# A change to a kernel

A Trainium2 kernel in raw Bass. Each change is traced through the code before it is run; then its result is given, and at the end why.

## The inputs

From the reference program:

~~~python
kernel_name = 'mk_recurrent_d2_jaxref_r4_41cfc6'
~~~

The reference program's inputs, by name, type and shape:

~~~text
L0_attn_x: float32 [4, 1024, 256]
L0_attn_qkv_w: float32 [256, 768]
L0_attn_qkv_b: float32 [768]
L0_attn_proj_w: float32 [256, 256]
L0_attn_proj_b: float32 [256]
L0_attn_rel_bias: float32 [127, 16]
L0_ffn_w_router: float32 [256, 32]
L0_ffn_w_gate: float32 [32, 256, 256]
L0_ffn_w_up: float32 [32, 256, 256]
L0_ffn_w_down: float32 [32, 256, 256]
L1_attn_Wq: float32 [256, 256]
L1_attn_bq: float32 [256]
L1_attn_Wk: float32 [256, 256]
L1_attn_bk: float32 [256]
L1_attn_Wv: float32 [256, 256]
L1_attn_bv: float32 [256]
L1_ffn_Wg: float32 [256, 8]
L1_ffn_bg: float32 [8]
L1_ffn_W1: float32 [8, 256, 1024]
L1_ffn_b1: float32 [8, 1024]
L1_ffn_W2: float32 [8, 1024, 256]
L1_ffn_b2: float32 [8, 256]
~~~

## The kernel

This version passes the check below. Parts that the changes do not touch are left out, as marked.

~~~python
import numpy as np
import concourse.bass as bass
from concourse import mybir
F32 = mybir.dt.float32
I32 = mybir.dt.int32
ALU = mybir.AluOpType
ACT = mybir.ActivationFunctionType
AX = mybir.AxisListType
P = 128
BATCH, SEQ, D = 4, 1024, 256
T = BATCH * SEQ
NT = T // P
KD = D // P
LN_EPS = 1e-5
HEADS, WIN = 16, 64
HD = D // HEADS
PAIRS = HEADS // 2
E0, F0 = 32, 256
CAP = -(-5 * T // (4 * E0))
SLOTS0 = E0 * CAP
E1, F1, TOPK = 8, 1024, 2
PAIR_SLOTS, SINGLE_SLOTS, PAIRS_BEFORE = T * TOPK // (2 * P), E1, 18
MIXED = range(PAIRS_BEFORE, PAIRS_BEFORE + SINGLE_SLOTS)
SLOT_TILES = [2] * PAIRS_BEFORE + [1, 2] * SINGLE_SLOTS + [2] * (PAIR_SLOTS - MIXED.stop)
SLOT_AT = [*range(0, 2 * MIXED.start, 2), *[at for n in MIXED for at in (2 * PAIR_SLOTS + n - MIXED.start, 2 * n)],
           *range(2 * MIXED.stop, 2 * PAIR_SLOTS, 2)]
NSLOT = len(SLOT_TILES)
# ... lines 28 to 31 left out
UNIT_EPS, TOPK_EPS = 1e-8, 1e-8
CONST_COLS = {}
def constants():
    p = np.arange(P)
    parts = [
# ... lines 37 to 41 left out
        ("iota0", np.tile(np.arange(E0), (P, 1))),
        ("iota0_low", np.tile(np.arange(E0) - E0, (P, 1))),
        ("iota1_low", np.tile(np.arange(E1) - E1, (P, 1))),
        ("token", (np.arange(NT) * P)[None, :] + p[:, None] + 1),
        ("row_no", np.tile(np.arange(P), (P, 1))),
        ("row_aside", 3 * T + 1 + np.arange(TILES1)[None, :] % 2 * P + p[:, None]),
        ("slot_start", np.tile(np.array(SLOT_AT) * P, (P, 1))),
# ... lines 49 to 64 left out
CONSTS = constants()
class Waits:
    def __init__(self, engine):
        self.engine, self.seen = engine, {}
    def wait_ge(self, sem, value):
        if self.seen.get(sem, 0) < value:
            self.engine.wait_ge(sem, value)
            self.seen[sem] = value
class Count:
    def __init__(self):
        self.n = 0
    def step(self):
        self.n += 1
        return 1
class Use:
    def __init__(self, bank, before, filled, emptied):
        self.bank, self.before, self.filled, self.emptied = bank, before, filled, emptied
class Banks:
    def __init__(self):
        self.fills, self.frees, self.use = [0] * 8, [0] * 8, {}
    def take(self, item, bank, frees=1):
        before = self.frees[bank]
        self.fills[bank] += 1
        self.frees[bank] += frees
        self.use[item] = Use(bank, before, self.fills[bank], self.frees[bank])
GT = 4 * CAP // P
GROUP = 4
UNITS, UW, UT, SR, PR0, STEPS = NT // 2, 4, 2 * P, 2, 3, 2 * NT
FIRST_TILES = 7
RR, TILES0, ROWS_AT_ONCE = 4, SLOTS0 // P, 8
FIRST_EXPERT_STEP = 8
POOL_STEPS = [*range(9), *range(50, STEPS)]
QUARTERS = NT // 4
def schedule0(banks):
    plan, turns = [], {"misc": 0, "gu": 0}
    def bank_of(kind):
        turns[kind] += 1
        return {"misc": (2, 3), "gu": (4, 5)}[kind][turns[kind] % 2]
    def add(what, *at):
        item = (what, *at)
        plan.append(item)
        if what in ("q", "v", "pturn", "oturn", "proj", "rows", "down"):
            banks.take(item, bank_of("misc"))
        elif what == "k":
            banks.take(item, bank_of("misc"), 2)
        elif what == "gu":
            banks.take(item, bank_of("gu"))
        elif what == "score":
            banks.take(item, at[0] % 2)
        elif what == "pv":
            banks.take((*item, 0), 6)
            banks.take((*item, 1), 7)
        elif what == "turn":
            layer, g = at
            for t in range(g, g + 8, 2):
                banks.take(("turn", layer, t // 2), (4, 5)[(t // 2) % 2])
        elif what == "logits0" and at[0] in (8, 24):
            banks.take(("logits0", at[0] // 16), 6 + at[0] // 16)
        elif what == "route0_count":
            for i in range(2):
                banks.take(("before0", i), 4 + i)
                banks.take(("total0", i), 6 + i)
        elif what == "route0_sum":
            banks.take(item, 4)
        elif what == "fold":
            for n in range(3):
                for c in range(KD):
                    banks.take(("wf", n, c), c)
            banks.take(("bf",), 2)
        elif what == "route1":
            banks.take(item, 4)
    def routing():
        for what in ("best", "hot", "count", "put", "rows", "sum", "known", "get", "gate"):
            add(f"route0_{what}")
            yield
# ... lines 140 to 192 left out
    def advance(generator, n=1):
        return [next(generator, generator) for _ in range(n)][-1] is generator
    route, ffn, combine = routing(), experts(), combination()
    def turned(g):
        add("turn", 0, g)
        add("logits0", g)
# ... lines 199 to 231 left out
    for _ in combine:
        pass
    return plan
CH = 2 * P
CHUNKS, PER_BATCH = T // CH, SEQ // CH
QQ, KK, VV = 0, 1, 2
HR, FIRST_H_BANK = 3, 2
WR = 3
XR = 4
YR = 6
ROW_PARTS = range(4), range(4, 2 * NT // ROWS_AT_ONCE)
ROW_GROUPS = [(k, t) for t in range(0, NT, ROWS_AT_ONCE) for k in range(TOPK)]
DX = D + E1
XS_AT = CHUNKS + 1
IN_ORDER = NSLOT - 7
PASS_AT_ONCE = 2
STORE_AT = IN_ORDER + QUARTERS // PASS_AT_ONCE + 1
FR, SR1, PR1 = 5, 2, 3
NO_ROW = 2 * T
def schedule1(banks):
    plan, turns = [], {"spectra": 0}
    def add(what, *at):
        item = (what, *at)
        plan.append(item)
        if what == "spectra":
            for n in (KK, VV, QQ):
                turns["spectra"] += 1
                banks.take(("spectra", at[0], n), turns["spectra"] % 2)
        elif what == "nyq_count":
            banks.take(("nyq_upto",), 2)
            banks.take(("nyq_total",), 3)
        elif what == "route1_count":
            banks.take(("before1",), 4)
            banks.take(("total1",), 5)
        elif what == "nyq_turn":
            banks.take(item, 6)
        elif what == "inverse" or item == ("rows_of", 0):
            banks.take(item, 7)
        elif what == "xg_turn":
            banks.take(item, 6)
        elif what == "w1":
            if at[0] == 0:
                for c in range(HR):
                    banks.take((*item, c), FIRST_H_BANK + c)
        elif what == "w2":
            banks.take(item, 5)
# ... lines 278 to 296 left out
    add("nyq_turn")
    add("spectra", 2)
    add("bind", 0)
    add("magnitudes", 1)
    add("route1_rest")
    add("xg_turn", 0)
    unstored = list(range(IN_ORDER, NSLOT))
    def passes(n):
        return range(QUARTERS)[PASS_AT_ONCE * (n - IN_ORDER):][:PASS_AT_ONCE] if n >= IN_ORDER else ()
    for n in range(NSLOT):
        ch = n + 1
        if n + XR - 1 < NSLOT:
            add("load_rows1", n + XR - 1)
# ... lines 310 to 333 left out
        for q in passes(n - 1):
            add("store_pass", q)
        if n + WR < NSLOT:
            add("load_weights", n + WR)
        if XS_AT <= n < XS_AT + 2 * QUARTERS and n < IN_ORDER:
            add("load_xs", *divmod(n - XS_AT, 2))
        if n >= STORE_AT:
            for _ in range(3):
                if unstored[0] < n:
                    add("store_final", unstored.pop(0))
    add("final", NSLOT - 1)
    for n in unstored:
        add("store_final", n)
    add("last")
    return plan
def build(nc, a, out):
    top, SBUF_END = [16512], 229344
    def place(name, shape, dtype=F32):
        size = 4
        for n in shape[1:]:
            size *= n
        t = nc.alloc_sbuf_tensor_at(name, list(shape), dtype, offset=top[0])
        top[0] += -(-size // 32) * 32
        assert top[0] <= SBUF_END, (name, top[0])
        return t
    def dram(name, shape):
        return nc.dram_tensor(name, shape, F32, kind="Internal").ap()
    signal = nc.alloc_semaphore
    PS = nc.alloc_psum_tensor("PS", [P, 8, 512], F32)
# ... lines 363 to 376 left out
    xn_view = xn_dram.rearrange("(t p) d -> p t d", p=P)
# ... lines 378 to 380 left out
    C = {n: const[:, lo:hi] for n, (lo, hi) in CONST_COLS.items()}
# ... lines 382 to 387 left out
    out_to = place("out_to", [P, TILES1], I32)
# ... lines 389 to 393 left out
    NB = D + 1
    RN = E1 + 3
# ... lines 396 to 402 left out
    X = place("X", [P, NT, D])
    xn_base = top[0]
    XN = place("XN", [P, NT, D])
    after_xn = top[0]
    XT = place("XT", [P, NT // 2, KD, 2 * P])
    s_base = top[0]
    S = place("S", [P, NT, D])
# ... lines 410 to 437 left out
    KB = place("KB", [P, KD, UW, 4, WIN])
    VW = 2 * HD + 1
    VB = place("VB", [P, 2, 2, PAIRS, 2, VW])
# ... lines 441 to 444 left out
    PT = place("PT", [P, 2, KD, 4, P])
    after_pt = top[0]
    inv_sum = place("inv_sum", [P, KD, 4, 2])
    O = place("O", [P, 2, PAIRS, HD])
    OT = place("OT", [P, 2, P])
# ... lines 450 to 473 left out
    sc1 = place("sc1", [P, NT, E1])
    prob1 = place("prob1", [P, NT, E1])
    tmp1 = place("tmp1", [P, NT, E1])
    hot1 = place("hot1", [P, TOPK, NT, E1])
# ... lines 478 to 492 left out
    owner = place("owner", [P, 2, NSLOT, E1])
    owner_f = place("owner_f", [P, 2, NSLOT])
    in_singles = place("in_singles", [P, NSLOT])
    slot_f = place("slot_f", [P, TOPK, NT])
    slot1 = place("slot1", [P, TOPK, NT], I32)
    weight1 = place("weight1", [P, TOPK, NT])
    weight_of = place("weight_of", [P, 2, NT, E1])
    tile_i = place("tile_i", [P, TOPK, NT], I32)
    tile_f = place("tile_f", [P, TOPK, NT])
    in_tile = place("in_tile", [P, TOPK, NT])
    hot_tile = place("hot_tile", [P, 2, ROWS_AT_ONCE, TILES1])
    hot_row = place("hot_row", [P, 2, ROWS_AT_ONCE, P])
    row_v = place("row_v", [P, TILES1])
# ... lines 506 to 521 left out
    Z = place("Z", [P, 3, 3, 2, CH])
    SQ = place("SQ", [P, 2, 3, 2, CH])
    MAG = place("MAG", [P, 3, 3, CH])
    PR = place("PR", [P, 2, 4, CH])
    RUN = place("RUN", [P, 2, 2, CH])
    U = place("U", [P, 2, 2, CH])
    s1 = place("s1", [P, 2, 2, D])
    KF = KF1
    top[0] = persistent_top
    WE = place("WE", [P, WR, WEXP])
# ... lines 532 to 534 left out
    b1 = [WE[:, i, KD * F1 + KF * D:KD * F1 + KF * D + KF] for i in range(WR)]
    b2 = [WE[:, i, WEXP - D:WEXP] for i in range(WR)]
    top[0] = persistent_top + -(-4 * WR * WEXP // 32) * 32
    xg = [place(f"xg{i}", [P, 2, DX]) for i in range(XR - 1)]
    xgT = place("xgT", [P, 2, KD, 2 * P])
    chosen = place("chosen", [P, NSLOT, E1])
    part_w = place("part_w", [P, 2, 2, E1])
    slot_w = place("slot_w", [P, 2, 2])
    assert top[0] <= after_xn
    top[0] = s_base
    hT = place("hT", [P, 2, KF, 2 * P])
    y1 = place("y1", [P, YR, 2, D])
    xg.append(place(f"xg{XR - 1}", [P, 2, DX]))
    assert top[0] <= work
# ... lines 549 to 551 left out
    top[0] = work
    xs += [place(f"xs{q}", [P, 2, 4, D]) for q in range(QUARTERS // 2, QUARTERS)]
    sums_of = place("sums_of", [P, PR1, 4, D])
    gate_of = place("gate_of", [P, 4, D])
    xs_of = place("xs_of", [P, SR1, 2, 3 * D])
    fin = place("fin", [P, FR, 2, D])
    const_in = signal("const_in")
    x_in = [signal(f"x{q}_in") for q in range(QUARTERS)]
    filled = signal("pool_filled")
    router0_in, qkv_w_in, attn_in = signal("router0_in"), signal("qkv_w_in"), signal("attn_in")
    router1_in, dft_in = signal("router1_in"), signal("dft_in")
    wn_in = [signal(f"wn{n}_in") for n in range(3)]
    ln_stat, ln_aggr, ln_var = signal("ln_stat"), signal("ln_aggr"), signal("ln_var")
# ... lines 565 to 586 left out
    def wait_layer0_end(w):
        u = use["proj", NT - 1]
        w.wait_ge(free[u.bank], u.emptied)
        for i in range(2):
            w.wait_ge(y0_out[i], 16 * E0)
# ... lines 592 to 596 left out
    weight1_ready, owner_ready = signal("weight1_ready"), signal("owner_ready")
# ... lines 598 to 607 left out
    sums_zeroed, weights_saved = signal("sums_zeroed"), signal("weights_saved")
    weight_step, chosen_ready, slot_w_step, y_biased, y_summed = (signal("weight_step"), signal("chosen_ready"),
                                                                  signal("slot_w_step"), signal("y_biased"), signal("y_summed"))
    gated_pass, gate_step, pass_ready, pass_stored = (signal("gated_pass"), signal("gate_step"), signal("pass_ready"),
                                                      signal("pass_stored"))
    xs_of_in = [signal(f"xs_of{i}_in") for i in range(SR1)]
    gated_fin, fin_step, fin_ready = signal("gated_fin"), signal("fin_step"), signal("fin_ready")
    stored = [signal(f"stored{i}") for i in range(FR)]
    def wait_x_free(w):
        w.wait_ge(x1_saved, 16 * QUARTERS)
        w.wait_ge(xn_saved, 16 * (NT // 8))
        last = use["turn", 1, NT // 2 - 1]
        w.wait_ge(full[last.bank], last.filled)
    def wait_rows_known(w):
        w.wait_ge(rows_ready, 3)
        w.wait_ge(weights_saved, 16)
        w.wait_ge(chosen_ready, 1)
    def wait_attn1_end(w):
        for i in range(2):
            w.wait_ge(s1_saved[i], 16 * (CHUNKS // 2))
        w.wait_ge(ran, 2 * CHUNKS)
        w.wait_ge(summed, 2 * CHUNKS)
    def wait_sums(w, n):
        w.wait_ge(y1_out, 16 * sum(SLOT_TILES[:n + 1]))
    def tensor(e):
        w = Waits(e)
        def fill_from(u):
            w.wait_ge(free[u.bank], u.before)
        def emptied(item):
            w.wait_ge(free[use[item].bank], use[item].emptied)
        def turn(layer, g):
            w.wait_ge(const_in, 16)
            for pair in range(g // 2, g // 2 + 4):
                u = use["turn", layer, pair]
                fill_from(u)
                out_v = PS[:, u.bank, :].rearrange("p (k n) -> p k n", k=KD)
                for k in range(KD):
                    for j in range(2):
                        w.wait_ge(ln_xn, NT * layer + 2 * pair + j + 1)
                        m = e.transpose(out_v[:, k, j * P:(j + 1) * P], XN[:, 2 * pair + j, k * P:(k + 1) * P], ident)
                m.then_inc(full[u.bank], 1)
# ... lines 649 to 918 left out
    def vector(e):
        w = Waits(e)
        step, nyq_n, inv_n, bind_n = Count(), Count(), Count(), Count()
        def filled_by(u):
            w.wait_ge(full[u.bank], u.filled)
# ... lines 924 to 949 left out
        def over_experts(v, n_e):
            return v.unsqueeze(2).to_broadcast([P, NT, n_e])
        def over_tiles(v, n_e):
            return v.unsqueeze(1).to_broadcast([P, NT, n_e])
        def routed():
            w.wait_ge(route, step.n)
        def first_best(scores, best, iota_low, n_e, tmp, hot, first):
            routed()
            e.tensor_tensor(tmp, scores, over_experts(best, n_e), ALU.is_equal).then_inc(route, step.step())
            routed()
            e.scalar_tensor_tensor(out=tmp, in0=tmp, scalar=-float(n_e), in1=over_tiles(iota_low, n_e), op0=ALU.mult,
                                   op1=ALU.add).then_inc(route, step.step())
            routed()
            e.tensor_reduce(first, tmp, AX.X, ALU.min).then_inc(route, step.step())
            routed()
            e.tensor_scalar(first, first, float(n_e), None, ALU.add).then_inc(route, step.step())
            routed()
            return e.tensor_tensor(hot, over_tiles(iota_low, n_e), over_experts(first, n_e), ALU.is_equal)
        def make_reset(reset):
            e.memset(reset, 1.0).then_inc(route, step.step())
            routed()
            e.memset(reset[:, :, 0:1], 0.0).then_inc(reset_ready, 1)
# ... lines 972 to 1207 left out
        def nyq_done():
            w.wait_ge(nyq_step, nyq_n.n)
        def inv_done():
            w.wait_ge(inv_step, inv_n.n)
        for what, *at in plan1:
# ... lines 1213 to 1282 left out
            elif what == "route1_slots":
# ... lines 1284 to 1286 left out
                routed()
                e.tensor_scalar(count_f[:, :], count_f[:, :], float(P - 1), None, ALU.add).then_inc(route, step.step())
                routed()
                e.tensor_copy(count_i[:, :], count_f[:, :]).then_inc(route, step.step())
# ... lines 1291 to 1303 left out
                e.tensor_scalar(singles[:, :], rows_end[:, 0, E1 - 1:E1], float(PAIR_SLOTS * 2 * P), None,
                                ALU.max).then_inc(route, step.step())
                routed()
                e.tensor_scalar(rows_end[:, 1, :], rows_end[:, 1, :], singles[:, 0:1], None, ALU.add).then_inc(
# ... lines 1308 to 1312 left out
                e.tensor_tensor(rows_base[:, 1, :], rows_base[:, 1, :], rows_end[:, 0, :], ALU.subtract).then_inc(
                    route, step.step())
                e.tensor_tensor(later1[:, :, :], tmp1[:, :, :], over_tiles(whole, E1), ALU.is_ge).then_inc(
                    route, step.step())
                routed()
                e.tensor_tensor(later1[:, :, :], later1[:, :, :], over_tiles(rows_base[:, 1, :], E1), ALU.mult).then_inc(
                    route, step.step())
                e.tensor_tensor(both1[:, :, :], tmp1[:, :, :], over_tiles(rows_base[:, 0, :], E1), ALU.add).then_inc(
                    route, step.step())
                routed()
                e.tensor_tensor(both1[:, :, :], both1[:, :, :], later1[:, :, :], ALU.add).then_inc(route, step.step())
                for k in range(TOPK):
                    routed()
                    e.tensor_tensor(tmp1[:, :, :], both1[:, :, :], hot1[:, k, :, :], ALU.mult).then_inc(route, step.step())
                    routed()
                    e.tensor_reduce(slot_f[:, k, :], tmp1[:, :, :], AX.X, ALU.add).then_inc(route, step.step())
                routed()
                e.tensor_copy(slot1[:, :, :], slot_f[:, :, :]).then_inc(slot1_ready, 1)
# ... lines 1331 to 1333 left out
                routed()
                e.tensor_copy(tile_f[:, :, :], tile_i[:, :, :]).then_inc(route, step.step())
                routed()
                e.scalar_tensor_tensor(out=in_tile[:, :, :], in0=tile_f[:, :, :], scalar=-float(P), in1=slot_f[:, :, :],
# ... lines 1338 to 1356 left out
            elif what == "rows_known":
# ... lines 1358 to 1362 left out
                w.wait_ge(row_step, 1)
                e.tensor_scalar(row_v[:, :], row_token[:, :], 0.0, None, ALU.max).then_inc(row_step, 1)
                w.wait_ge(row_step, 2)
                e.tensor_copy(token_of[:, :], row_v[:, :]).then_inc(rows_ready, 1)
# ... lines 1367 to 1372 left out
                e.scalar_tensor_tensor(out=row_to[:, 0, :], in0=row_token[:, :], scalar=3.0, in1=row_empty[:, :],
                                       op0=ALU.mult, op1=ALU.add).then_inc(row_step, 1)
                e.tensor_copy(out_to[:, :], row_to[:, 1, :]).then_inc(rows_ready, 1)
                w.wait_ge(row_step, 6)
                e.tensor_scalar(row_to[:, 0, :], row_to[:, 0, :], 2.0, None, ALU.add).then_inc(row_step, 1)
                w.wait_ge(row_step, 7)
                e.tensor_copy(sum_to[:, :], row_to[:, 0, :]).then_inc(rows_ready, 1)
            elif what == "route1_owners":
                for i in range(2):
                    e.tensor_tensor(owner[:, i, :, :], rows_end[:, i, :].unsqueeze(1).to_broadcast([P, NSLOT, E1]),
                                    C["slot_start"].unsqueeze(2).to_broadcast([P, NSLOT, E1]), ALU.is_le).then_inc(
                        route, step.step())
                e.tensor_scalar(in_singles[:, :], C["slot_start"], singles[:, 0:1], None, ALU.is_ge).then_inc(
                    route, step.step())
                routed()
                e.tensor_reduce(owner_f[:, :, :], owner[:, :, :, :], AX.X, ALU.add).then_inc(route, step.step())
                routed()
                e.tensor_tensor(owner_f[:, 1, :], owner_f[:, 1, :], owner_f[:, 0, :], ALU.subtract).then_inc(
# ... lines 1391 to 1395 left out
                routed()
                e.tensor_scalar(owner_f[:, 0, :], owner_f[:, 0, :], float(E1 - 1), None, ALU.min).then_inc(
                    route, step.step())
                routed()
                e.tensor_copy(slot_expert[:, :], owner_f[0:1, 0, :]).then_inc(owner_ready, 1)
            elif what == "route1_weights":
# ... lines 1402 to 1405 left out
                e.reciprocal(sum1[:, :], sum1[:, :]).then_inc(route, step.step())
                routed()
                for k in range(TOPK):
                    e.tensor_tensor(weight1[:, k, :], best1[:, k, :], sum1[:, :], ALU.mult).then_inc(weight_step, 1)
                w.wait_ge(weight_step, 2)
                for k in range(TOPK):
                    e.tensor_tensor(weight_of[:, k, :, :], hot1[:, k, :, :], over_experts(weight1[:, k, :], E1),
                                    ALU.mult).then_inc(weight_step, 1)
                w.wait_ge(weight_step, 4)
                e.tensor_tensor(weight_of[:, 0, :, :], weight_of[:, 0, :, :], weight_of[:, 1, :, :], ALU.add).then_inc(
                    weight1_ready, 1)
            elif what == "route1_rest":
                wait_x_free(w)
                e.tensor_tensor(chosen[:, :, :], C["row_no"][:, 0:E1].unsqueeze(1).to_broadcast([P, NSLOT, E1]),
                                owner_f[:, 0, :].unsqueeze(2).to_broadcast([P, NSLOT, E1]), ALU.is_equal).then_inc(
                    chosen_ready, 1)
            elif what == "bind":
# ... lines 1423 to 1468 left out
            elif what == "w2":
                n, = at
                u, tiles, i = use["w2", n], SLOT_TILES[n], n % 2
                w.wait_ge(xg_in[n % XR], 16 * sum(SLOT_TILES[n % XR:n + 1:XR]))
                w.wait_ge(chosen_ready, 1)
                if n >= 2:
                    w.wait_ge(y_summed, sum(SLOT_TILES[:n - 1]))
                e.tensor_tensor(part_w[:, i, 0:tiles, :], xg[n % XR][:, 0:tiles, D:DX],
                                chosen[:, n, :].unsqueeze(1).to_broadcast([P, tiles, E1]), ALU.mult).then_inc(slot_w_step, 1)
                w.wait_ge(slot_w_step, 2 * n + 1)
                e.tensor_reduce(slot_w[:, i, 0:tiles], part_w[:, i, 0:tiles, :], AX.X, ALU.add).then_inc(slot_w_step, 1)
                filled_by(u)
                w.wait_ge(we_in[n % WR], 16 * (n // WR + 1))
                wait_rows_known(w)
                if n >= YR:
                    wait_sums(w, n - YR)
                if n - YR >= IN_ORDER:
                    w.wait_ge(fin_step, 2 * (n - YR - IN_ORDER) + 1)
                e.tensor_tensor(y1[:, n % YR, 0:tiles, :], PS[:, u.bank, 0:tiles * D].rearrange("p (j d) -> p j d", d=D),
                                b2[n % WR].unsqueeze(1).to_broadcast([P, tiles, D]), ALU.add).then_inc(free[u.bank], 1)
                w.wait_ge(free[u.bank], u.emptied)
                w.wait_ge(slot_w_step, 2 * n + 2)
                for j in range(tiles):
                    if n < IN_ORDER:
                        e.tensor_scalar(y1[:, n % YR, j, :], y1[:, n % YR, j, :], slot_w[:, i, j:j + 1], None,
                                        ALU.mult).then_inc(y_summed, 1)
                    else:
                        w.wait_ge(xs_of_in[i], 16 * sum(SLOT_TILES[IN_ORDER + (n - IN_ORDER) % SR1:n + 1:SR1]))
                        e.scalar_tensor_tensor(out=y1[:, n % YR, j, :], in0=y1[:, n % YR, j, :],
                                               scalar=slot_w[:, i, j:j + 1], in1=xs_of[:, i, j, 2 * D:3 * D], op0=ALU.mult,
                                               op1=ALU.add).then_inc(y_summed, 1)
            elif what == "pass":
                q, = at
                i = q % PR1
                w.wait_ge(gated_pass, q + 1)
                e.scalar_tensor_tensor(out=sums_of[:, i, :, :], in0=gate_of[:, :, :], scalar=1.0, in1=sums_of[:, i, :, :],
# ... lines 1505 to 1509 left out
                e.scalar_tensor_tensor(out=xs[q][:, 0, :, :], in0=sums_of[:, i, :, :], scalar=0.5, in1=xs[q][:, 0, :, :],
                                       op0=ALU.mult, op1=ALU.add).then_inc(pass_ready, 1)
            elif what == "final":
                n, = at
                nth, tiles, i, r = n - IN_ORDER, SLOT_TILES[n], n % FR, n % SR1
                out_v = fin[:, i, 0:tiles, :]
                w.wait_ge(gated_fin, nth + 1)
                e.scalar_tensor_tensor(out=out_v, in0=out_v, scalar=1.0, in1=y1[:, n % YR, 0:tiles, :], op0=ALU.add,
                                       op1=ALU.mult).then_inc(fin_step, 1)
                w.wait_ge(fin_step, 2 * nth + 1)
                w.wait_ge(xs_of_in[r], 16 * sum(SLOT_TILES[IN_ORDER + (n - IN_ORDER) % SR1:n + 1:SR1]))
                e.tensor_tensor(out_v, out_v, xs_of[:, r, 0:tiles, D:2 * D], ALU.mult).then_inc(fin_step, 1)
                w.wait_ge(fin_step, 2 * nth + 2)
                e.scalar_tensor_tensor(out=out_v, in0=out_v, scalar=0.5, in1=xs_of[:, r, 0:tiles, 0:D], op0=ALU.mult,
                                       op1=ALU.add).then_inc(fin_ready, 1)
    def scalar(e):
        w = Waits(e)
        def filled_by(u):
            w.wait_ge(full[u.bank], u.filled)
        for what, *at in plan0:
# ... lines 1530 to 1579 left out
            elif what == "fold":
                for n in range(3):
# ... lines 1582 to 1585 left out
                    w.wait_ge(bf_part, n + 1)
                    e.activation(b_rep[:, :, :], bn[:, n, :].unsqueeze(2).to_broadcast([P, KD, P]), ACT.Copy).then_inc(
                        b_rep_done, 1)
                filled_by(use["bf",])
# ... lines 1590 to 1666 left out
        for what, *at in plan1:
# ... lines 1668 to 1732 left out
            elif what == "final":
                n, = at
                i, nth = n % FR, n - IN_ORDER
                w.wait_ge(y_summed, sum(SLOT_TILES[:n + 1]))
                if n - FR >= IN_ORDER:
                    w.wait_ge(stored[i], 16 * sum(SLOT_TILES[IN_ORDER + (n - IN_ORDER) % FR:n:FR]))
                e.activation(fin[:, i, 0:SLOT_TILES[n], :], y1[:, n % YR, 0:SLOT_TILES[n], :], ACT.Tanh, bias=0.0,
                             scale=0.5).then_inc(gated_fin, 1)
    def gpsimd(e):
        w = Waits(e)
        def load_rows0(n):
            w.wait_ge(rows0_known, 1)
            w.wait_ge(xn0_saved, 16 * (NT // 8))
            w.wait_ge(ln_xn, NT)
            if n >= RR:
                u = use["rows", n - RR]
                w.wait_ge(full[u.bank], u.filled)
            e.indirect_dma_start(
                out=rows0[:, n % RR, :], out_offset=None, in_=xn0_dram,
                in_offset=bass.IndirectOffsetOnAxis(ap=token0_of[:, n:n + 1], axis=0), bounds_check=T - 1,
                oob_is_err=False).then_inc(rows_in[n % RR], 16)
# ... lines 1754 to 1756 left out
        e.dma_start(table[0:3 * T, :].rearrange("(p r h) d -> p r h d", p=P, h=3)[:, :, 2, :],
                    S[:, 0:1, :].to_broadcast([P, NT, D])).then_inc(sums_zeroed, 16)
        e.dma_start(table[3 * T:, :].rearrange("(p r) d -> p r d", p=P),
                    S[:, 0:1, :].to_broadcast([P, 2, D])).then_inc(sums_zeroed, 16)
        e.memset(KB[:, :, :, :, :], 0.0).then_inc(filled, 1)
        e.memset(VB[:, :, :, :, :, :], 0.0).then_inc(filled, 1)
# ... lines 1763 to 1765 left out
        for what, *at in plan0:
            if what == "route0_rows":
                w.wait_ge(const_in, 16)
                for i in range(NT // ROWS_AT_ONCE):
# ... lines 1770 to 1772 left out
                    e.tensor_tensor(hot_tile0[:, some, :], hot_tile0[:, some, :],
                                    numbers.unsqueeze(2).to_broadcast([P, ROWS_AT_ONCE, TILES0]), ALU.mult).then_inc(
                        hot_tile0_ready, 1)
            elif what == "load_rows0":
# ... lines 1777 to 1789 left out
            elif what == "down":
                ex, = at
                i, u, first = ex % 2, use["down", ex], ex * CAP
                w.wait_ge(y0_copied, ex + 1)
                e.dma_start(result0[first:first + P, :], y0[:, i, 0, :]).then_inc(y0_out[i], 16)
                w.wait_ge(free[u.bank], u.emptied)
                e.dma_start(result0[first + P:first + CAP, :], y0[0:CAP - P, i, 1, :]).then_inc(y0_out[i], 16)
            elif what == "mix_gather":
                q, = at
# ... lines 1799 to 1809 left out
        for what, *at in plan1:
            if what == "spectra":
                ch, = at
                w.wait_ge(squared, ch + 1)
                if ch < 3:
                    w.wait_ge(x1_ready, QUARTERS)
                else:
                    w.wait_ge(q_scaled, ch - 2)
                e.tensor_tensor(MAG[:, ch % 3, :, :], SQ[:, ch % 2, :, 0, :], SQ[:, ch % 2, :, 1, :], ALU.add).then_inc(
                    mag_ready, 1)
            elif what == "rows_of":
                w.wait_ge(const_in, 16)
                for i in ROW_PARTS[at[0]]:
# ... lines 1823 to 1825 left out
                    e.tensor_tensor(hot_tile[:, i % 2, :, :], hot_tile[:, i % 2, :, :],
                                    numbers.unsqueeze(2).to_broadcast([P, ROWS_AT_ONCE, TILES1]), ALU.mult).then_inc(
                        hot_tile_ready, 1)
            elif what == "load_rows1":
                n, = at
                w.wait_ge(rows_ready, 1)
                if n < XR:
                    wait_x_free(w)
                    w.wait_ge(weights_saved, 16)
                    if n == XR - 1:
                        wait_rows_known(w)
                else:
                    last = use["xg_turn", n - XR]
                    w.wait_ge(full[last.bank], last.filled)
                    w.wait_ge(slot_w_step, 2 * (n - XR) + 1)
                for j in range(SLOT_TILES[n]):
                    tile = SLOT_AT[n] + j
                    e.indirect_dma_start(
                        out=xg[n % XR][:, j, :], out_offset=None, in_=xn_dram,
                        in_offset=bass.IndirectOffsetOnAxis(ap=token_of[:, tile:tile + 1], axis=0), bounds_check=T - 1,
                        oob_is_err=False).then_inc(xg_in[n % XR], 16)
            elif what == "y1_out":
                n, = at
                w.wait_ge(rows_ready, 3)
                w.wait_ge(y_summed, sum(SLOT_TILES[:n + 1]))
                if n == 0:
                    w.wait_ge(sums_zeroed, 32)
# ... lines 1853 to 1857 left out
                for j in range(SLOT_TILES[n]):
                    tile = SLOT_AT[n] + j
                    e.indirect_dma_start(
                        out=table, out_offset=bass.IndirectOffsetOnAxis(ap=sum_to[:, tile:tile + 1], axis=0),
                        in_=y1[:, n % YR, j, :], in_offset=None, bounds_check=3 * T + 2 * P - 1, oob_is_err=True,
                        compute_op=ALU.add if n < IN_ORDER else ALU.bypass).then_inc(y1_out, 16)
            elif what == "load_sums":
                n, = at
# ... lines 1866 to 1868 left out
                wait_attn1_end(w)
                w.wait_ge(x1_saved, 16 * QUARTERS)
                if n - SR1 >= IN_ORDER:
                    w.wait_ge(fin_ready, n - SR1 - IN_ORDER + 1)
                for j in range(SLOT_TILES[n]):
                    tile = SLOT_AT[n] + j
# ... lines 1875 to 1878 left out
            elif what == "store_final":
                n, = at
                i = n % FR
                w.wait_ge(fin_ready, n - IN_ORDER + 1)
                w.wait_ge(pass_stored, 16 * QUARTERS)
                w.wait_ge(rows_ready, 3)
                for m in range(max(IN_ORDER, n - FR), n):
                    w.wait_ge(stored[m % FR], 16 * sum(SLOT_TILES[IN_ORDER + (m - IN_ORDER) % FR:m + 1:FR]))
                for j in range(SLOT_TILES[n]):
                    tile = SLOT_AT[n] + j
                    e.indirect_dma_start(
                        out=out, out_offset=bass.IndirectOffsetOnAxis(ap=out_to[:, tile:tile + 1], axis=0),
                        in_=fin[:, i, j, :], in_offset=None, bounds_check=T - 1, oob_is_err=False).then_inc(stored[i], 16)
            elif what == "last":
                for i in range(FR):
                    w.wait_ge(stored[i], 16 * sum(t for n, t in enumerate(SLOT_TILES) if IN_ORDER <= n and n % FR == i))
    def sync(e):
        w = Waits(e)
        def load_gate_up(ex):
            if ex >= 2:
                u = use["gu", ex - 2, 1]
                w.wait_ge(full[u.bank], u.filled)
            for n, name in enumerate(("w_gate", "w_up")):
                e.dma_start(wgt0[:, ex % 2, n, :, :], a[name][ex].rearrange("(k p) n -> p k n", p=P)).then_inc(gu_in[ex % 2], 16)
        def load_down(ex):
            if ex >= 2:
                u = use["down", ex - 2]
                w.wait_ge(full[u.bank], u.filled)
            e.dma_start(wgt0[:, ex % 2, 2, :, :], a["w_down"][ex].rearrange("(k p) n -> p k n", p=P)).then_inc(dn_in[ex % 2], 16)
# ... lines 1908 to 1925 left out
        for what, *at in plan0:
# ... lines 1927 to 1948 left out
            elif what == "norm":
                g = at[1]
                w.wait_ge(ln_xn, NT + g + 8)
                e.dma_start(xn_view[:, g:g + 8, 0:D], XN[:, g:g + 8, :]).then_inc(xn_saved, 16)
            elif what == "mix_add":
                q, = at
                w.wait_ge(x1_ready, q + 1)
                e.dma_start(x1_view[:, 4 * q:4 * q + 4, :], X[:, 4 * q:4 * q + 4, :]).then_inc(x1_saved, 16)
        def load_xs(q, half):
            e.dma_start(xs[q][:, half, :, :], xs_view[:, half, 4 * q:4 * q + 4, :]).then_inc(x_in[q], 16)
        for what, *at in plan1:
# ... lines 1960 to 1973 left out
            elif what == "inverse":
                ch, = at
                u = use["inverse", ch]
                w.wait_ge(free[u.bank], u.emptied)
                e.dma_start(xs_view[:, 1, 2 * ch:2 * ch + 2, :], s1[:, ch % 2, :, :]).then_inc(s1_saved[ch % 2], 16)
            elif what == "route1_weights":
                w.wait_ge(weight1_ready, 1)
                e.dma_start(xn_view[:, :, D:DX], weight_of[:, 0, :, :]).then_inc(weights_saved, 16)
            elif what == "load_weights":
                n, = at
                w.wait_ge(owner_ready, 1)
                if n < WR:
                    wait_x_free(w)
                else:
                    last = use["w2", n - WR]
                    w.wait_ge(free[last.bank], last.emptied)
                expert = e.value_load(slot_expert[0:1, n:n + 1], min_val=0, max_val=E1 - 1)
                e.dma_start(WE[:, n % WR, :], a["experts1"][bass.ds(expert, 1), :, :].rearrange("o p n -> (o p) n")).then_inc(
                    we_in[n % WR], 16)
            elif what == "load_xs":
                wait_attn1_end(w)
                load_xs(*at)
            elif what == "load_pass":
                q, = at
                wait_attn1_end(w)
                wait_sums(w, IN_ORDER - 1 + q // PASS_AT_ONCE)
                if q >= PR1:
                    w.wait_ge(pass_ready, q - PR1 + 1)
# ... lines 2002 to 2007 left out
            elif what == "last":
                w.wait_ge(pass_stored, 16 * QUARTERS)
    with nc.Block() as block:
        block.tensor(tensor)
# ... lines 2012 to 2015 left out
def kernel(**inputs):
# ... lines 2017 to 2042 left out
    for name, v in data.items():
        arrays[f"in_{name}"] = np.ascontiguousarray(v)
        a[name] = nc.dram_tensor(f"in_{name}", v.shape, mybir.dt.from_np(v.dtype), kind="ExternalInput").ap()
    out = nc.dram_tensor("out", (T, D), F32, kind="ExternalOutput").ap()
# ... lines 2047 to 2050 left out
~~~

## The check

Each version is built for the chip and then run in the instruction-level simulator with its race detector on. The run must end, and the outputs must be finite and agree with the reference within bounds. A version can fail by a data race, a semaphore race, a deadlock, NaN or inf, wrong values, a read of memory that it has not written, or a refusal by the build. The simulator fills memory that was never written with NaN and refuses most reads of bytes that still belong to an earlier tile.

## Change 1, to the kernel above

~~~diff
--- before.py
+++ after.py
@@ -241,11 +241,10 @@
 YR = 6
 ROW_PARTS = range(4), range(4, 2 * NT // ROWS_AT_ONCE)
 ROW_GROUPS = [(k, t) for t in range(0, NT, ROWS_AT_ONCE) for k in range(TOPK)]
-DX = D + E1
-XS_AT = CHUNKS + 1
-IN_ORDER = NSLOT - 7
+DX = D + 2 * E1
+XS_AT = PAIRS_BEFORE
+IN_ORDER = NSLOT - 6
 PASS_AT_ONCE = 2
-STORE_AT = IN_ORDER + QUARTERS // PASS_AT_ONCE + 1
 FR, SR1, PR1 = 5, 2, 3
 NO_ROW = 2 * T
 def schedule1(banks):
@@ -300,7 +299,6 @@
     add("magnitudes", 1)
     add("route1_rest")
     add("xg_turn", 0)
-    unstored = list(range(IN_ORDER, NSLOT))
     def passes(n):
         return range(QUARTERS)[PASS_AT_ONCE * (n - IN_ORDER):][:PASS_AT_ONCE] if n >= IN_ORDER else ()
     for n in range(NSLOT):
@@ -337,13 +335,10 @@
             add("load_weights", n + WR)
         if XS_AT <= n < XS_AT + 2 * QUARTERS and n < IN_ORDER:
             add("load_xs", *divmod(n - XS_AT, 2))
-        if n >= STORE_AT:
-            for _ in range(3):
-                if unstored[0] < n:
-                    add("store_final", unstored.pop(0))
+    for n in range(IN_ORDER, NSLOT - 1):
+        add("store_final", n)
     add("final", NSLOT - 1)
-    for n in unstored:
-        add("store_final", n)
+    add("store_final", NSLOT - 1)
     add("last")
     return plan
 def build(nc, a, out):
@@ -496,7 +491,9 @@
     slot_f = place("slot_f", [P, TOPK, NT])
     slot1 = place("slot1", [P, TOPK, NT], I32)
     weight1 = place("weight1", [P, TOPK, NT])
-    weight_of = place("weight_of", [P, 2, NT, E1])
+    weight_of = place("weight_of", [P, NT, 2, E1])
+    turn_of = sc1[:, 0:2 * TOPK * NT // E1, :].rearrange("p (a k n) e -> p a k (n e)", a=2, k=TOPK)
+    comes_last = sc1[:, 2 * TOPK * NT // E1:3 * TOPK * NT // E1, :].rearrange("p (k n) e -> p k (n e)", k=TOPK)
     tile_i = place("tile_i", [P, TOPK, NT], I32)
     tile_f = place("tile_f", [P, TOPK, NT])
     in_tile = place("in_tile", [P, TOPK, NT])
@@ -538,8 +535,8 @@
     xg = [place(f"xg{i}", [P, 2, DX]) for i in range(XR - 1)]
     xgT = place("xgT", [P, 2, KD, 2 * P])
     chosen = place("chosen", [P, NSLOT, E1])
-    part_w = place("part_w", [P, 2, 2, E1])
-    slot_w = place("slot_w", [P, 2, 2])
+    part_w = place("part_w", [P, 2, 2, 2, E1])
+    slot_w = place("slot_w", [P, 2, 2, 2])
     assert top[0] <= after_xn
     top[0] = s_base
     hT = place("hT", [P, 2, KF, 2 * P])
@@ -555,6 +552,8 @@
     gate_of = place("gate_of", [P, 4, D])
     xs_of = place("xs_of", [P, SR1, 2, 3 * D])
     fin = place("fin", [P, FR, 2, D])
+    fin_f = place("fin_f", [P, NSLOT - IN_ORDER, 2])
+    fin_to = place("fin_to", [P, NSLOT - IN_ORDER, 2], I32)
     const_in = signal("const_in")
     x_in = [signal(f"x{q}_in") for q in range(QUARTERS)]
     filled = signal("pool_filled")
@@ -611,7 +610,7 @@
     gated_pass, gate_step, pass_ready, pass_stored = (signal("gated_pass"), signal("gate_step"), signal("pass_ready"),
                                                       signal("pass_stored"))
     xs_of_in = [signal(f"xs_of{i}_in") for i in range(SR1)]
-    gated_fin, fin_step, fin_ready = signal("gated_fin"), signal("fin_step"), signal("fin_ready")
+    gated_fin, fin_step, fin_ready, fin_at = signal("gated_fin"), signal("fin_step"), signal("fin_ready"), signal("fin_at")
     stored = [signal(f"stored{i}") for i in range(FR)]
     def wait_x_free(w):
         w.wait_ge(x1_saved, 16 * QUARTERS)
@@ -1409,11 +1408,28 @@
                     e.tensor_tensor(weight1[:, k, :], best1[:, k, :], sum1[:, :], ALU.mult).then_inc(weight_step, 1)
                 w.wait_ge(weight_step, 2)
                 for k in range(TOPK):
-                    e.tensor_tensor(weight_of[:, k, :, :], hot1[:, k, :, :], over_experts(weight1[:, k, :], E1),
-                                    ALU.mult).then_inc(weight_step, 1)
+                    e.tensor_tensor(tmp1[:, :, :] if k else prob1[:, :, :], hot1[:, k, :, :],
+                                    over_experts(weight1[:, k, :], E1), ALU.mult).then_inc(weight_step, 1)
                 w.wait_ge(weight_step, 4)
-                e.tensor_tensor(weight_of[:, 0, :, :], weight_of[:, 0, :, :], weight_of[:, 1, :, :], ALU.add).then_inc(
-                    weight1_ready, 1)
+                e.tensor_tensor(weight_of[:, :, 0, :], prob1[:, :, :], tmp1[:, :, :], ALU.add).then_inc(weight1_ready, 1)
+                last_pair, aside = 2 * PAIR_SLOTS, 2 * MIXED.start - 0.5 - 2 * 2 * PAIR_SLOTS
+                e.tensor_scalar(turn_of[:, 1, :, :], tile_f[:, :, :], float(last_pair), None, ALU.is_ge).then_inc(weight_step, 1)
+                w.wait_ge(weight_step, 5)
+                e.scalar_tensor_tensor(out=turn_of[:, 0, :, :], in0=tile_f[:, :, :], scalar=aside, in1=turn_of[:, 1, :, :],
+                                       op0=ALU.add, op1=ALU.mult).then_inc(weight_step, 1)
+                w.wait_ge(weight_step, 6)
+                e.tensor_tensor(turn_of[:, 0, :, :], turn_of[:, 0, :, :], tile_f[:, :, :], ALU.add).then_inc(weight_step, 1)
+                w.wait_ge(weight_step, 7)
+                for k in range(TOPK):
+                    e.tensor_tensor(comes_last[:, k, :], turn_of[:, 0, k, :], turn_of[:, 0, 1 - k, :], ALU.is_gt).then_inc(
+                        weight_step, 1)
+                w.wait_ge(weight_step, 9)
+                w.wait_ge(weight1_ready, 1)
+                for k in range(TOPK):
+                    e.tensor_tensor(tmp1[:, :, :] if k else prob1[:, :, :], hot1[:, k, :, :],
+                                    over_experts(comes_last[:, k, :], E1), ALU.mult).then_inc(weight_step, 1)
+                w.wait_ge(weight_step, 11)
+                e.tensor_tensor(weight_of[:, :, 1, :], prob1[:, :, :], tmp1[:, :, :], ALU.add).then_inc(weight1_ready, 1)
             elif what == "route1_rest":
                 wait_x_free(w)
                 e.tensor_tensor(chosen[:, :, :], C["row_no"][:, 0:E1].unsqueeze(1).to_broadcast([P, NSLOT, E1]),
@@ -1473,10 +1489,12 @@
                 w.wait_ge(chosen_ready, 1)
                 if n >= 2:
                     w.wait_ge(y_summed, sum(SLOT_TILES[:n - 1]))
-                e.tensor_tensor(part_w[:, i, 0:tiles, :], xg[n % XR][:, 0:tiles, D:DX],
-                                chosen[:, n, :].unsqueeze(1).to_broadcast([P, tiles, E1]), ALU.mult).then_inc(slot_w_step, 1)
+                for j in range(tiles):
+                    m = e.tensor_tensor(part_w[:, i, j, :, :], xg[n % XR][:, j, D:DX].rearrange("p (h e) -> p h e", h=2),
+                                        chosen[:, n, :].unsqueeze(1).to_broadcast([P, 2, E1]), ALU.mult)
+                m.then_inc(slot_w_step, 1)
                 w.wait_ge(slot_w_step, 2 * n + 1)
-                e.tensor_reduce(slot_w[:, i, 0:tiles], part_w[:, i, 0:tiles, :], AX.X, ALU.add).then_inc(slot_w_step, 1)
+                e.tensor_reduce(slot_w[:, i, 0:tiles, :], part_w[:, i, 0:tiles, :, :], AX.X, ALU.add).then_inc(slot_w_step, 1)
                 filled_by(u)
                 w.wait_ge(we_in[n % WR], 16 * (n // WR + 1))
                 wait_rows_known(w)
@@ -1490,12 +1508,12 @@
                 w.wait_ge(slot_w_step, 2 * n + 2)
                 for j in range(tiles):
                     if n < IN_ORDER:
-                        e.tensor_scalar(y1[:, n % YR, j, :], y1[:, n % YR, j, :], slot_w[:, i, j:j + 1], None,
+                        e.tensor_scalar(y1[:, n % YR, j, :], y1[:, n % YR, j, :], slot_w[:, i, j, 0:1], None,
                                         ALU.mult).then_inc(y_summed, 1)
                     else:
                         w.wait_ge(xs_of_in[i], 16 * sum(SLOT_TILES[IN_ORDER + (n - IN_ORDER) % SR1:n + 1:SR1]))
                         e.scalar_tensor_tensor(out=y1[:, n % YR, j, :], in0=y1[:, n % YR, j, :],
-                                               scalar=slot_w[:, i, j:j + 1], in1=xs_of[:, i, j, 2 * D:3 * D], op0=ALU.mult,
+                                               scalar=slot_w[:, i, j, 0:1], in1=xs_of[:, i, j, 2 * D:3 * D], op0=ALU.mult,
                                                op1=ALU.add).then_inc(y_summed, 1)
             elif what == "pass":
                 q, = at
@@ -1513,6 +1531,11 @@
                 n, = at
                 nth, tiles, i, r = n - IN_ORDER, SLOT_TILES[n], n % FR, n % SR1
                 out_v = fin[:, i, 0:tiles, :]
+                first = SLOT_AT[n]
+                e.scalar_tensor_tensor(out=fin_f[:, nth, 0:tiles], in0=slot_w[:, n % 2, 0:tiles, 1], scalar=-float(NO_ROW),
+                                       in1=out_to[:, first:first + tiles], op0=ALU.mult, op1=ALU.add).then_inc(fin_at, 1)
+                w.wait_ge(fin_at, nth + 1)
+                e.tensor_scalar(fin_to[:, nth, 0:tiles], fin_f[:, nth, 0:tiles], float(NO_ROW), None, ALU.add)
                 w.wait_ge(gated_fin, nth + 1)
                 e.scalar_tensor_tensor(out=out_v, in0=out_v, scalar=1.0, in1=y1[:, n % YR, 0:tiles, :], op0=ALU.add,
                                        op1=ALU.mult).then_inc(fin_step, 1)
@@ -1882,12 +1905,9 @@
                 w.wait_ge(fin_ready, n - IN_ORDER + 1)
                 w.wait_ge(pass_stored, 16 * QUARTERS)
                 w.wait_ge(rows_ready, 3)
-                for m in range(max(IN_ORDER, n - FR), n):
-                    w.wait_ge(stored[m % FR], 16 * sum(SLOT_TILES[IN_ORDER + (m - IN_ORDER) % FR:m + 1:FR]))
                 for j in range(SLOT_TILES[n]):
-                    tile = SLOT_AT[n] + j
                     e.indirect_dma_start(
-                        out=out, out_offset=bass.IndirectOffsetOnAxis(ap=out_to[:, tile:tile + 1], axis=0),
+                        out=out, out_offset=bass.IndirectOffsetOnAxis(ap=fin_to[:, n - IN_ORDER, j:j + 1], axis=0),
                         in_=fin[:, i, j, :], in_offset=None, bounds_check=T - 1, oob_is_err=False).then_inc(stored[i], 16)
             elif what == "last":
                 for i in range(FR):
@@ -1977,8 +1997,8 @@
                 w.wait_ge(free[u.bank], u.emptied)
                 e.dma_start(xs_view[:, 1, 2 * ch:2 * ch + 2, :], s1[:, ch % 2, :, :]).then_inc(s1_saved[ch % 2], 16)
             elif what == "route1_weights":
-                w.wait_ge(weight1_ready, 1)
-                e.dma_start(xn_view[:, :, D:DX], weight_of[:, 0, :, :]).then_inc(weights_saved, 16)
+                w.wait_ge(weight1_ready, 2)
+                e.dma_start(xn_view[:, :, D:DX], weight_of[:, :, :, :].rearrange("p t h e -> p t (h e)")).then_inc(weights_saved, 16)
             elif what == "load_weights":
                 n, = at
                 w.wait_ge(owner_ready, 1)
~~~

### Trace

1. The diff, in order.
- Constants: `DX` 264 -> 272, `XS_AT` 17 -> 18, `IN_ORDER` 33 -> 34, `STORE_AT` dropped.
- `schedule1`: the interleaved `store_final` calls go. Slots 34..38 are stored after the loop, then `final` 39, then its store.
- `weight_of` becomes `[P, NT, 2, E1]`. `turn_of` and `comes_last` are views of `sc1`.
- `part_w` and `slot_w` gain a dimension of 2. `fin_f`, `fin_to` and semaphore `fin_at` are new.
- `route1_weights`: sums now use `prob1`/`tmp1`, with a last-turn flag added and `weight1_ready` reaching 2.
- `w2`: one multiply per tile, with the increment on the last; a reduce over both halves; scalar `slot_w[:, i, j, 0:1]`.
- `final`: computes `fin_to`; the second instruction has no increment.
- `store_final`: the waits on `stored` go and the index becomes `fin_to`.
- `sync`: waits for `weight1_ready` 2 and saves 16 columns.

2. Slot numbers. T = 4096, NT = 32, PAIR_SLOTS = 32, MIXED = 18..25. NSLOT = 18 + 16 + 6 = 40. Slots 34..39 are pairs 26..31, two tiles each, at tiles 52..62. `passes` for n = 34..37 gives quarters 0..7, and `passes(n - 1)` stores them by n = 38. `load_xs` runs n = 18..33, which is exactly 16 halves, all below 34. The counts fit.

3. Views. `sc1[:, 0:16, :]` splits as a=2, k=2, n=4, e=8, so the last axis is 32 = NT. `sc1[:, 16:24, :]` gives k=2 and 32. The two ranges are disjoint and contiguous per partition. Shapes agree with `tile_f` `[P, 2, 32]`.

4. Is the turn order the slot order? `aside` = 36 - 0.5 - 128 = -92.5. For tile 64+m: (64+m-92.5)*1 + 64+m = 35.5+2m. The single at 64+m runs just before pair tile 36+2m and after tile 35+2m. m=0: 35.5 lies between 35 and 36; m=7: 49.5 lies between 49 and 50. For tiles below 64 the product is 0 and the turn is the tile itself. Values are exact in fp32. A token's two experts differ and each slot loads one expert, so a tie cannot arise.

5. `weight_step`: 2 after the weights, 4 after the products, then 5, 6, 7, 9, 11, each waited before its reader. The first sum reads `prob1`/`tmp1`; they are rewritten only after `w.wait_ge(weight1_ready, 1)`. Earlier route readers are closed by `routed()` before the weights. `tmp1` is last read by reduces that increment `route`. Is `tile_f` written first? Its writer is in `route1_slots`; the plan lines giving the order of `route1_slots` and `route1_weights` are left out, so nothing is claimed from them. `sync` waits for 2, after both halves; the saved shape `[P, 32, 16]` matches D:DX. The declaration of `xn_dram` is left out.

6. Space. WEXP = 2048+2048+8+256 = 4360 floats, so `WE` takes 52320 bytes. `xg` 3*2176 = 6528, `xgT` 4096, `chosen` 1280, `part_w` 256, `slot_w` 32: 64512 in all. X plus XN is 65536 bytes; if `persistent_top` is X's base, 1024 remain. Its definition is left out. At `s_base`: 16384+12288+2176 = 30848, against S at 32768. The work area grows by 64+64 bytes; its total cannot be formed.

7. `w2` multiply. Operands are `[P, 2, 8]` on all three sides. The reduce takes `[P, 2, 2, 8]` to `[P, 2, 2]`. Only the last j increments `slot_w_step`; does 2n+1 cover j=0? The Trainium skill's TensorE page calls the VectorE queue strict FIFO. Its VectorE page warns that a following instruction can read stale data when no semaphore stands between; here the reduce does wait, on an instruction later than j=0. The same semaphore releases `xg` to `load_rows1`. In a strict FIFO, completion of j=1 follows that of j=0. How the race detector counts this is the remaining risk.

8. `slot_w` in `final`. w2(n) waited for 2n+2, so the read sees the flag. Could w2(n+2) overwrite it first? The position of `final` for inner n is in omitted lines, though `final` 39 follows the loop, suggesting n-1 at iteration n. `wait_ge(fin_at, nth + 1)` completes the read before later vector writes.

9. `fin_to`. Flag 1 gives `out_to` - 8192 + 8192 = `out_to`. Flag 0 gives `out_to` + 8192, beyond T-1 = 4095 and skipped with `oob_is_err=False`. Empty rows carry some `out_to` that the kernel already relied on being skipped; adding 0 or 8192 does not bring it back in range. Mixed int32/fp32 inputs are converted by VectorE, and all values are below 2^24. `out_to` is ready since w2 waited `rows_ready` 3.

10. `fin_to` has no increment; its Pool reader waits `fin_ready` nth+1. Three vector instructions follow it, with waits on `fin_step` 2nth+1 and 2nth+2 between them, before `fin_ready`. In the FIFO, the write has ended by then. This is the same kind of order as step 7.

11. Removed `stored` waits. They made the later slot of a token win. Now a token with both rows in 34..39 is stored only by its later slot; a token with one row there has that row last, since all other slots come earlier. Rows ending before 34 come from the passes, which wait for `wait_sums` through 33. Store rows are therefore distinct. The older code already issued j=0 and j=1 scatters to `out` with no wait between them, so distinct rows in one tensor are acceptable to the detector. `pass_stored` 128 is still waited.

12. Deadlock. Scalar `final` 39 waits `stored[4]` >= 32 from slot 34, whose store waits `fin_ready` 1 and the passes, all earlier in the plan. Slot 39's store follows that `final`, so its increments cannot meet the wait early. The reuse wait in `w2` for n - 6 >= 34 never arises: no slot 40 exists. `load_sums` 39 waits `fin_ready` 4, i.e. slot 37's `final`.

13. `fin_f` and `fin_to` lie over work memory. The first write follows w2(34), which waited `xs_of_in`, itself behind `wait_attn1_end`. Every nth has its own column, so no reuse occurs.

14. Weighing. No certain fault was found. The riskiest new access is the Pool read of `fin_to`, closed by `w.wait_ge(fin_ready, n - IN_ORDER + 1)` through vector order. Small risks remain in the omitted placement and plan order. A pass is expected.

Verdict before the run: it passes the check (chance of passing: 82 in 100).

### Result

The version passed the check.

## Why change 1 passed

A near version failed with a data race:

~~~text
RaceCondition: Single-core race (core 0)
WRITE(fin_to_192) without proper synchronization with prior op READ(fin_to_192) that updates stored4 to 16, but this WRITE only waited on stored4 >= 0.
Prior Instruction I-11438 :  PL DMACopy out=[dt.float32@out_set:[[256, 4096], [1, 256]]] in=[dt.float32@fin_190_set+2048:[[2560, 128], [1, 256]], dt.int32@fin_to_192_set+8:[[10, 128], [1, 1]], R[Pool_val_4095_11436]] queue=qPoolDynamic mode=Copy oob_is_err=False cce_op=AluOpType.bypass single_packet=False ant_dge_precooked=False  update:S[stored4]+=16
[cut]
~~~

From that version to this one:

~~~diff
--- before.py
+++ after.py
@@ -553,6 +553,6 @@
     xs_of = place("xs_of", [P, SR1, 2, 3 * D])
     fin = place("fin", [P, FR, 2, D])
-    fin_f = place("fin_f", [P, FR, 2])
-    fin_to = place("fin_to", [P, FR, 2], I32)
+    fin_f = place("fin_f", [P, NSLOT - IN_ORDER, 2])
+    fin_to = place("fin_to", [P, NSLOT - IN_ORDER, 2], I32)
     const_in = signal("const_in")
     x_in = [signal(f"x{q}_in") for q in range(QUARTERS)]
@@ -1533,8 +1533,8 @@
                 out_v = fin[:, i, 0:tiles, :]
                 first = SLOT_AT[n]
-                e.scalar_tensor_tensor(out=fin_f[:, i, 0:tiles], in0=slot_w[:, n % 2, 0:tiles, 1], scalar=-float(NO_ROW),
+                e.scalar_tensor_tensor(out=fin_f[:, nth, 0:tiles], in0=slot_w[:, n % 2, 0:tiles, 1], scalar=-float(NO_ROW),
                                        in1=out_to[:, first:first + tiles], op0=ALU.mult, op1=ALU.add).then_inc(fin_at, 1)
                 w.wait_ge(fin_at, nth + 1)
-                e.tensor_scalar(fin_to[:, i, 0:tiles], fin_f[:, i, 0:tiles], float(NO_ROW), None, ALU.add)
+                e.tensor_scalar(fin_to[:, nth, 0:tiles], fin_f[:, nth, 0:tiles], float(NO_ROW), None, ALU.add)
                 w.wait_ge(gated_fin, nth + 1)
                 e.scalar_tensor_tensor(out=out_v, in0=out_v, scalar=1.0, in1=y1[:, n % YR, 0:tiles, :], op0=ALU.add,
@@ -1908,5 +1908,5 @@
                 for j in range(SLOT_TILES[n]):
                     e.indirect_dma_start(
-                        out=out, out_offset=bass.IndirectOffsetOnAxis(ap=fin_to[:, i, j:j + 1], axis=0),
+                        out=out, out_offset=bass.IndirectOffsetOnAxis(ap=fin_to[:, n - IN_ORDER, j:j + 1], axis=0),
                         in_=fin[:, i, j, :], in_offset=None, bounds_check=T - 1, oob_is_err=False).then_inc(stored[i], 16)
             elif what == "last":
~~~

Slots 34 to 39 make six final slots, while `FR` is 5, so `n % FR` is 4 for both 34 and 39. The vector `final` branch writes `fin_to` before `w.wait_ge(gated_fin, nth + 1)`. The only wait on `stored[i]` for slot 39 is on ScalarE, ahead of the Tanh that raises `gated_fin`. It therefore orders the later vector writes of `fin`, but not the `fin_to` write.

The passing version keeps this right with `fin_to = place("fin_to", [P, NSLOT - IN_ORDER, 2], I32)` and index `nth`. There are six columns, each written once, so no store's offsets are rewritten.

The near version used `[P, FR, 2]` and index `i`. Its message shows the Pool DMA I-11438 reading `fin_to_192_set+8` in rows of 10, which is column 4, j = 0, and `fin_190_set+2048`, also column 4. That is slot 34's store. The later WRITE is likely slot 39's `tensor_scalar`, which "only waited on stored4 >= 0". The rule comes from the message: a rewrite must be ordered after the DMA that reads the bytes. The three differing places together remove the reuse.

The trace in hindsight. Step 13 decided it: "Every nth has its own column, so no reuse occurs". Step 14 ranked the opposite direction, write before Pool read, as riskiest. Step 12 found ScalarE's wait for `stored[4]` at 32, but did not note that it comes too late to protect `fin_to`.

Step 11 is inexact in "wait for wait_sums through 33": every pass waits for at least that, but 33 is the argument only for quarters 0 and 1; the argument is 33 + q // 2, reaching 36 for quarters 6 and 7.

Steps 7 and 10 lean on the strict FIFO of the vector queue, which the Trainium skill states on its TensorE page. The pass settles the simulator's view of those, not the chip's. Steps 5, 6, 8 and 9 rested partly on left-out lines: plan order, `persistent_top`, the place of `final`, and `out_to` for empty rows.

To carry over. When a change adds a side buffer beside a ring, compare its depth with the number of uses, and check that the writing engine's own wait for the old reader stands before the new write. A wait that guards the main buffer may come after it.
